# A change to a kernel

A Trainium2 kernel in raw Bass. Each change is traced through the code before it is run; then its result is given, and at the end why.

## The inputs

From the reference program:

~~~python
kernel_name = 'mk_gps_d1_gnn_r32_65b0d6'
~~~

The reference program's inputs, by name, type and shape:

~~~text
x: float32 [3125, 256]
src: int32 [53125]
dst: int32 [53125]
edge_weight: float32 [53125]
L0_gnn_W: float32 [256, 256]
L0_gnn_b: float32 [256]
L0_mix_Wqkv: float32 [768, 256]
L0_mix_ln1_g: float32 [256]
L0_mix_ln1_b: float32 [256]
L0_mix_W1: float32 [256, 256]
L0_mix_b1: float32 [256]
L0_mix_W2: float32 [256, 256]
L0_mix_b2: float32 [256]
L0_mix_ln2_g: float32 [256]
L0_mix_ln2_b: float32 [256]
L0_ffn_Wr: float32 [256, 8]
L0_ffn_br: float32 [8]
L0_ffn_W1: float32 [8, 256, 512]
L0_ffn_b1: float32 [8, 512]
L0_ffn_W2: float32 [8, 512, 256]
L0_ffn_b2: float32 [8, 256]
L0_ffn_gamma: float32 [256]
L0_ffn_beta: float32 [256]
~~~

## The kernel

This version passes the check below. Parts that the changes do not touch are left out, as marked.

~~~python
import concourse.bass as bass
from concourse import mybir
from contextlib import ExitStack, contextmanager
def gps_layer_program(nc, x, row, col, weight, gnn_wT, gnn_b, qkv_wT, ln1_g, ln1_b, mix_w1T, mix_b1,
                      mix_w2T, mix_b2, ln2_g, ln2_b, router_w, router_b, exp_w1, exp_b1, exp_w2, exp_b2,
                      ffn_g, ffn_b, out, xg_dram):
    f32, bf16, i32, u32 = mybir.dt.float32, mybir.dt.bfloat16, mybir.dt.int32, mybir.dt.uint32
    f32r = mybir.dt.float32r
    ALU, ACT, AX = mybir.AluOpType, mybir.ActivationFunctionType, mybir.AxisListType
    P = 128
    N, C = out.shape
    TILES = x.shape[0] // P
# ... lines 13 to 16 left out
    CC = C // P
# ... lines 18 to 22 left out
    EK = row.shape[1]
    GC = 13
    NG = EK // GC
    LC = 64
    assert NG * GC == EK and NG % 4 == 0 and TILES + GC + (TILES * (P - 1)) // P <= LC
    GS = 4
    SETS = NG // GS
    CH = GS * GC
    QS4, CQ = SETS // 2, 2 * CH
    assert CQ <= P and CH <= P // 2 and QS4 * TILES <= 512 and 2 * SETS * TILES + TILES <= 512 and NG // 2 * TILES <= 512
    HAND = 6
    HANDS = 3
    RC = HANDS * HAND
    ROUNDS = 2 * PAIRS
    COLS = -(-(EK + TILES - 1) // HAND) * HAND
    TAIL = COLS // HAND - ROUNDS * HANDS
    assert TAIL == 2 and COLS <= 512
    VE = P + HH
    NH = TOPK * FJ
    BLK = 2 * P
# ... lines 43 to 45 left out
    assert NBLK == PAIRS and NBLK % 2 == 0 and NH == 8
    ctx = ExitStack()
    with ctx:
        def sb(name, shape, dt=f32):
            return scope.enter_context(nc.sbuf_tensor(name, shape, dt))
        def sem(name):
            return ctx.enter_context(nc.semaphore(name))
        scope = ctx
        X = sb("X", [P, TILES * C])
# ... lines 55 to 68 left out
        iota_c = sb("iota_c", [P, COLS])
        ones = sb("ones", [P, P])
        onesb = sb("onesb", [P, P], bf16)
        before_me = sb("before_me", [P, P], bf16)
        zerosb = sb("zerosb", [P, P], bf16)
        zeros = sb("zeros", [P, P])
# ... lines 75 to 87 left out
        iota_i = sb("iota_i", [P, COLS], i32)
# ... lines 89 to 94 left out
        EROW = sb("EROW", [P, EK], i32)
        ECOL = sb("ECOL", [P, EK], i32)
        EW = sb("EW", [P, EK])
        EBI = sb("EBI", [P, EK], i32)
        EBF = sb("EBF", [P, EK], bf16)
        LANE = sb("LANE", [P, EK])
        LCOL = sb("LCOL", [P, EK])
        EPC = sb("EPC", [P, EK])
        ECOLF, EROWF, EBIGF = LCOL, LANE, sb("EBIGF", [P, EK])
        SLOT = sb("SLOT", [P, EK])
        SLOTI = EBI
        TMPI = sb("TMPI", [P, EK], i32)
        JMAP = sb("JMAP", [P, NG])
        JPAIR = sb("JPAIR", [P, NG // 2])
        OH = sb("OH", [P, TILES, EK], bf16)
        MT = sb("MT", [P, SETS, TILES, GC], bf16)
        SELJ = sb("SELJ", [P, GS, P], bf16)
        PRD = sb("PRD", [P, 2, TILES, GC])
        LH = sb("LH", [P, 4, GC, LC])
        OI = sb("OI", [P, 4, GC, P])
        GSW = sb("GSW", [P, 2, P])
        GSP = sb("GSP", [P, 2, P])
        OJ = sb("OJ", [P, 2, COLS])
# ... lines 118 to 121 left out
        PLACE = sb("PLACE", [P, GS, GC])
        MKF = sb("MKF", [P, GC])
        MK = sb("MK", [P, GC], bf16)
        J1 = sb("J1", [P, GS])
# ... lines 126 to 137 left out
        EE = sb("EE", [P, 2, SETS, GS, TILES])
        LB = sb("LB", [P, NG, TILES])
        DCB = sb("DCB", [P, NG, TILES])
# ... lines 141 to 146 left out
        CMP = sb("CMP", [P, COLS])
        scope.close()
        scope = sort_scope
        AS = sb("AS", [P, 4, GC, P])
        LD = sb("LD", [P, GC, P])
        scope.close()
        scope = until_ffn
        SW = sb("SW", [P, COLS])
        SPI = sb("SPI", [P, COLS], i32)
        SLI = sb("SLI", [P, COLS], i32)
        SLO = sb("SLO", [P, COLS])
        SIX = sb("SIX", [P, COLS], i32)
# ... lines 159 to 215 left out
        bank = [ctx.enter_context(nc.psum_tensor(f"bank{n}", [P, 512], f32)) for n in range(8)]
# ... lines 217 to 237 left out
        dve_step = sem("dve_step")
        act_step = sem("act_step")
        pool_step = sem("pool_step")
        oh_made = sem("oh_made")
        counted = sem("counted")
        cnt_ready = sem("cnt_ready")
        prefix_done = sem("prefix_done")
        tp_ready = sem("tp_ready")
        m_ready = sem("m_ready")
        dd_ready = sem("dd_ready")
        ee_ready = sem("ee_ready")
        el_done = sem("el_done")
        lb_ready = sem("lb_ready")
        ed_done = sem("ed_done")
        ed_read = sem("ed_read")
        rank_done = [sem(f"rank_done{s}") for s in range(2)]
        rank_read = [sem(f"rank_read{s}") for s in range(2)]
        bid_cmp = sem("bid_cmp")
        bid_sum = sem("bid_sum")
# ... lines 257 to 262 stand in the diff
        gs_ready = [sem(f"gs_ready{j}") for j in range(2)]
        oj_ready = [sem(f"oj_ready{j}") for j in range(2)]
        placed = [sem(f"placed{j}") for j in range(2)]
        lanes_ready = sem("lanes_ready")
        table_done = sem("table_done")
        slots_ready = sem("slots_ready")
        x_biased = sem("x_biased")
        gathered = [sem(f"gathered{h}") for h in range(HANDS)]
        sel_ready = sem("sel_ready")
        chunk_mm = [sem(f"chunk_mm{s}") for s in range(2)]
        x_added = sem("x_added")
        a_tp = sem("a_tp")
        a_xt = sem("a_xt")
        kv_done = [sem(f"kv_done{s}") for s in range(2)]
        nk_ready = sem("nk_ready")
        ek_ready = sem("ek_ready")
        ks_ready = sem("ks_ready")
        kvacc_done = sem("kvacc_done")
# ... lines 281 to 324 left out
        up_done = sem("up_done")
        gelu_done = sem("gelu_done")
        hl_ready = sem("hl_ready")
        down_done = [sem(f"down_done{s}") for s in range(2)]
        y_read = [sem(f"y_read{s}") for s in range(2)]
        w1_split = sem("w1_split")
        b2_ready = sem("b2_ready")
        res_ready = sem("res_ready")
        v3_ready = sem("v3_ready")
        rs3_ready = sem("rs3_ready")
        yo_ready = [sem(f"yo_ready{s}") for s in range(2)]
        out_done = [sem(f"out_done{s}") for s in range(2)]
        WEIGHTS_IN = 16 * 12
        block = ctx.enter_context(nc.Block())
        def tile(t):
            return bass.ds(t * C, C)
        def toks(t, n=P):
            return bass.ds(t * P, n)
# ... lines 343 to 355 stand in the diff
        def a_at(i):
            return A_PAIRS * i
        def b_at(i):
            return B_FIRST + B_PAIRS * i
        def turned_tile(t):
            return bank[t if t < 4 else 6 + t % 2][:, 0:C]
        def batch_of(t):
# ... lines 363 to 369 stand in the diff
            return m[:, bass.ds((4 * i + s) * GC, GC)].rearrange("p (k o) -> p k o", o=1).to_broadcast([P, GC, n])
        def per_row(n):
            return iota_ps[:, 0:n].rearrange("p (o m) -> p o m", o=1).to_broadcast([P, GC, n])
        class Chain:
            def __init__(self, eng, s):
                self.eng, self.s, self.n, self.local = eng, s, 0, 0
            def mark(self, ins):
                ins.then_inc(self.s, 1)
                self.n = self.n + 1
                self.local += 1
            def settle(self):
                self.eng.wait_ge(self.s, self.n)
            def link(self, ins):
                self.mark(ins)
                self.settle()
            @contextmanager
            def loop(self, trips, per, first=0):
                base = self.n
                with self.eng.Fori(first, first + trips) as i:
                    self.n, self.local = i * per + (base - first * per), 0
                    yield i
                    assert self.local == per, (self.local, per)
                self.n = base + trips * per
        @block.sync
        def _(sp):
            sp.dma_start(EROW[:, :], row).then_inc(e_in, 16)
            sp.dma_start(ECOL[:, :], col).then_inc(e_in, 16)
            sp.dma_start(EW[:, :], weight).then_inc(e_in, 16)
            for n, (lo, hi) in enumerate(X_PARTS):
                sp.dma_start(X[:, lo * C:hi * C].rearrange("p (t c) -> p t c", c=C),
# ... lines 400 to 415 left out
            with sp.Fori(0, PAIRS // 2) as h:
# ... lines 417 to 435 left out
            with sp.Fori(0, NBLK) as b:
# ... lines 437 to 442 left out
        def _(pool):
            chain = Chain(pool, pool_step)
            chain.mark(pool.iota(iota_i[:, :], pattern=[[1, COLS]], base=0, channel_multiplier=0))
            chain.mark(pool.iota(local_i[:, :], pattern=[[0, 1]], base=0, channel_multiplier=1))
            chain.settle()
# ... lines 448 to 450 left out
            for m in (ident, ones, zeros, before_me, hmask):
                chain.mark(pool.memset(m[:, :], 0.0 if m.name in ("ident", "zeros") else 1.0))
# ... lines 453 to 457 left out
            chain.settle()
            chain.mark(pool.affine_select(out=ident[:, :], in_=ident[:, :], compare_op=ALU.not_equal, fill=1.0,
                                          base=0, pattern=[[-1, P]], channel_multiplier=1))
            chain.mark(pool.affine_select(out=before_me[:, :], in_=before_me[:, :], compare_op=ALU.is_ge, fill=0.0,
# ... lines 462 to 471 left out
            for h in range(2):
# ... lines 473 to 475 left out
                for kind in range(2):
                    for u in range(2):
                        groups = TRI[:, 2 * (kind + 1) + h, u * P // 2:u * P // 2 + CH].rearrange("p (j k) -> p j k", k=GC)
                        chain.mark(pool.affine_select(out=groups, in_=groups, compare_op=ALU.is_ge, fill=0.0,
                                                      base=h * CH + kind * GC - 1, pattern=[[GC, GS], [0, GC]],
                                                      channel_multiplier=-1))
            chain.settle()
            pool.tensor_copy(iota_c[:, :], iota_i[:, :]).then_inc(pool_const, 1)
            def rank_table(n):
                pool.tensor_tensor(MT[:, n, :, :], TP[:, n, :].rearrange("p (b o) -> p b o", o=1).to_broadcast([P, TILES, GC]),
                                   MK[:, :].rearrange("p (o k) -> p o k", o=1).to_broadcast([P, TILES, GC]), ALU.mult).then_inc(m_ready, 1)
            pool.wait_ge(tp_ready, 1)
            for n in range(SETS):
                rank_table(n)
            pool.wait_ge(parts_ready, 1)
            chain.link(pool.tensor_tensor(EPC[:, :], ECOLF[:, :], EROWF[:, :], ALU.add))
            pool.tensor_tensor(EPC[:, :], EPC[:, :], EBIGF[:, :], ALU.add).then_inc(epc_ready, 1)
            pool.wait_ge(dd_ready, 1)
            first_chunk = PLACE[0:P // 2, :, 0:1].rearrange("p (o j) k -> p o j k", o=1).to_broadcast([P // 2, SETS, GS, TILES])
            for n, m in enumerate((LOFF, DD)):
                pool.tensor_tensor(EE[0:P // 2, n, :, :, :],
                                   m[0:P // 2, :, :].rearrange("p s (o b) -> p s o b", o=1).to_broadcast([P // 2, SETS, GS, TILES]),
                                   first_chunk, ALU.mult).then_inc(ee_ready, 1)
            pool.wait_ge(w_in, WEIGHTS_IN)
            chain.link(pool.tensor_tensor(L2B, L2B, GNB[:, :], ALU.add))
            for t in range(TILES):
                pool.wait_ge(xn_ready, t + 1)
                pool.tensor_tensor(X[:, tile(t)], X[:, tile(t)], L2B, ALU.add).then_inc(x_biased, 1)
            def columns_and_rows(i):
                for s in range(4):
                    pool.wait_ge(lh_ready, 4 * i + (s + 1))
# ... lines 507 to 513 stand in the diff
            columns_and_rows(0)
            with pool.Fori(1, NG // 4) as i:
                columns_and_rows(i)
            def gather(c):
                r, at = divmod(c, RC)
                k = at % HAND
                if r and k % 2 == 0:
                    pair = (c - RC) // 2
                    pool.wait_ge(chunk_mm[pair % 2], pair // 2 + 1)
                pool.indirect_dma_start(RING[:, at, :], None, xg_dram,
                                        bass.IndirectOffsetOnAxis(ap=SIX[:, c:c + 1], axis=0)
                                        ).then_inc(gathered[at // HAND], 16)
            pool.wait_ge(slots_ready, 1)
            pool.wait_ge(xg_out[0], 16 * (PAIRS // 2 + 1))
            pool.wait_ge(xg_out[1], 16 * (PAIRS // 2))
            for c in range(COLS):
                gather(c)
            def residuals(t):
                pool.wait_ge(f_tp, t + 1)
                pool.tensor_tensor(XN[:, tile(t)], XN[:, tile(t)], B2C[:, :], ALU.add).then_inc(res_ready, 1)
                pool.tensor_tensor(X[:, tile(t)], X[:, tile(t)], FB, ALU.add).then_inc(res_ready, 1)
# ... lines 535 to 547 left out
        def _(act):
# ... lines 549 to 560 left out
            def normalise(t):
                act.activation(XN[:, tile(t)], X[:, tile(t)], ACT.Identity, bias=NM[:, t:t + 1],
# ... lines 563 to 580 left out
            for t in range(TILES):
                xg_tile(t)
                if t == LB_AFTER:
                    for n in range(2):
                        act.wait_ge(el_done, n + 1)
                        act.copy(LB[:, n * NG // 2:(n + 1) * NG // 2, :],
                                 bank[6 + n][:, 0:NG // 2 * TILES].rearrange("p (g b) -> p g b", b=TILES)).then_inc(lb_ready, 1)
# ... lines 588 to 591 left out
            def lanes(i, s, other):
                if not first_of(i):
                    act.wait_ge(grp_done, 4 * i + (s - 3))
                act.wait_ge(oi_ready[other], i + s // 2)
                for k in range(GC):
                    ins = act.activation(LD[:, k, :], iota[:, :], ACT.Abs, scale=-1.0, bias=LANE[:, bass.ds((4 * i + s) * GC + k, 1)])
                chain.link(ins)
                act.activation(OI[:, s, :, :], LD[:, :, :], ACT.Relu, scale=-1.0, bias=ones[:, 0:1]).then_inc(oi_ready[s], 1)
            def evacuate(i, j):
                act.wait_ge(placed[j], i)
                for u in range(2):
                    s = 2 * j + u
                    act.wait_ge(grp_done, 4 * i + (s + 1))
                    act.copy(GSW[u * LC:(u + 1) * LC, j, :], bank[s][0:LC, 0:P])
                    ins = act.copy(GSP[u * LC:(u + 1) * LC, j, :], bank[s][LC:2 * LC, 0:P])
                ins.then_inc(gs_ready[j], 1)
            def sort_step(i):
                lanes(i, 0, 2)
                evacuate(i - 1, 1)
# ... lines 611 to 618 stand in the diff
            with chain.loop(NG // 4 - EARLY_STEPS, 2, first=EARLY_STEPS) as i:
                sort_step(i)
            evacuate(NG // 4 - 1, 1)
            for s in range(2):
                act.wait_ge(g_done[s], PAIRS + (s == 0))
            def loop_a(i, slots):
                m = len(slots)
                act.wait_ge(a_tp, i + 1)
                if i:
                    act.wait_ge(q_done, i)
                act.copy(XT[:, :, 0:m, :], bank[0][:, 0:m * C].rearrange("p (s c n) -> p c s n", c=CC, n=P)).then_inc(a_xt, 1)
                if i:
                    act.wait_ge(ks_ready, i)
                    act.wait_ge(kvacc_done, i)
                for s in slots:
                    act.wait_ge(kv_done[s], i + 1)
                    nk = act.activation(NK[:, s, :], bank[2 + s][:, 0:C], ACT.Relu, scale=-1.0)
                    if s == slots[-1]:
                        nk.then_inc(nk_ready, 1)
# ... lines 638 to 705 left out
            def ffn_normalise(ts):
                for t in ts:
                    act.wait_ge(f_rstd, batch_of(t) + 1)
                    act.activation(XN[:, tile(t)], X[:, tile(t)], ACT.Identity, bias=NM[:, t:t + 1],
# ... lines 710 to 724 left out
            act.activation(R[0:1, 1, 4:5], zeros[0:1, 0:1], ACT.Exp)
# ... lines 726 to 730 left out
            act.activation(R[0:1, 1, 5:6], zeros[0:1, 0:1], ACT.Gelu)
# ... lines 732 to 751 left out
        def _(dve):
# ... lines 753 to 756 left out
            def settle_for_aggr():
                chain.settle()
                V.memset(carrier[0:1, 0:1], 0.0)
            def mean_and_variance(lo=0, hi=TILES):
# ... lines 761 to 765 left out
                chain.settle()
                chain.mark(V.tensor_scalar(MV[:, lo:hi, 0], sd, 0.5, None, ALU.mult))
                chain.mark(V.scalar_tensor_tensor(out=rs, in0=rs, scalar=0.25, in1=rs, op0=ALU.mult, op1=ALU.mult))
                chain.settle()
                return V.scalar_tensor_tensor(out=MV[:, lo:hi, 1], in0=nm, scalar=1.0 / C, in1=rs, op0=ALU.mult, op1=ALU.add)
            def tile_statistics(t, done):
                V.bn_stats(ST[:, bass.ds(t * 6, 6)], X[:, tile(t)]).then_inc(done, 1)
            dve.wait_ge(iota_ready, 1)
            chain.link(V.tensor_scalar(local_i[:, :], local_i[:, :], LC - 1, None, ALU.bitwise_and))
            chain.link(V.tensor_copy(local_p[:, :], local_i[:, :]))
            chain.link(V.tensor_scalar(PLACE[:, :, :].rearrange("p j k -> p (j k)"), iota[:, 0:CH], local_p[:, 0:1], None, ALU.is_equal))
            chain.mark(V.tensor_reduce(MKF[:, :], PLACE[:, :, :].rearrange("p j k -> p k j"), AX.X, ALU.add))
            chain.link(V.tensor_reduce(J1[:, :], PLACE[:, :, :], AX.X, ALU.add))
            chain.mark(V.tensor_copy(MK[:, :], MKF[:, :]))
            chain.mark(V.tensor_copy(SELJ[:, :, :], J1[:, :].rearrange("p (j o) -> p j o", o=1).to_broadcast([P, GS, P])))
# ... lines 781 to 783 left out
            for b in range(TILES):
                V.tensor_scalar(OH[:, b, :], EBF[:, :], iota[:, b:b + 1], None, ALU.is_equal).then_inc(oh_made, 1)
# ... lines 786 to 791 left out
            chain.settle()
# ... lines 793 to 799 left out
            chain.settle()
            dve.wait_ge(std_ready, 1)
            chain.link(V.reciprocal(RS[:, :], SD[:, :]))
            V.scalar_tensor_tensor(out=NM[:, :], in0=MV[:, :, 0], scalar=-1.0, in1=RS[:, :],
                                   op0=ALU.mult, op1=ALU.mult).then_inc(rstd_ready, 1)
            chain.mark(V.tensor_scalar(flat2(F01I), flat2(F01I), 7, None, ALU.arith_shift_right))
            chain.mark(V.tensor_copy(NBI[:, :], NBF[:, :]))
            chain.settle()
            chain.mark(V.tensor_copy(flat2(F01), flat2(F01I)))
            chain.mark(V.tensor_scalar(NBI[:, :], NBI[:, :], 7, None, ALU.arith_shift_right))
            chain.settle()
# ... lines 811 to 813 left out
            chain.settle()
            chain.mark(V.tensor_tensor_scan(flat(LINC), flat(RS8), flat(TCH), 0.0, ALU.mult, ALU.add))
            chain.mark(V.tensor_tensor_scan(CBI[:, :], ones[:, 0:TILES], NBF[:, :], 0.0, ALU.mult, ALU.add))
            chain.settle()
            chain.mark(V.tensor_tensor(flat(LOFF), flat(LINC), flat(TCH), ALU.subtract))
            chain.mark(V.tensor_tensor(CB[:, :], CBI[:, :], NBF[:, :], ALU.subtract))
            chain.settle()
            chain.mark(V.tensor_tensor(flat(LREL), flat(LOFF), F0, ALU.subtract))
            chain.mark(V.tensor_tensor(CBD[:, :], CB[:, :], ident[:, 0:TILES], ALU.mult))
            chain.settle()
            chain.mark(V.scalar_tensor_tensor(out=flat(S0), in0=flat(LREL), scalar=float(P), in1=bank[7][:, 0:SETS * TILES],
                                              op0=ALU.mult, op1=ALU.add))
            chain.mark(V.tensor_reduce(CBP[:, :], CBD[:, :], AX.X, ALU.add))
            chain.settle()
            chain.link(V.tensor_copy(flat(S0I), flat(S0)))
            for half, mask in ((0, P - 1), (1, (LC - 1) * P)):
                rows = flat(S0I)[half * P // 2:(half + 1) * P // 2, :]
                chain.mark(V.tensor_scalar(rows, rows, mask, None, ALU.bitwise_and))
            chain.settle()
            V.tensor_copy(flat(TP), flat(S0I)).then_inc(tp_ready, 1)
            V.tensor_scalar(CMP[:, :], iota_c[:, :], CBP[:, 0:1], None, ALU.is_ge).then_inc(bid_cmp, 1)
# ... lines 835 to 838 left out
            def group_columns():
                half = NG // 2
                for n in range(2):
                    dve.wait_ge(lb_ready, n + 1)
                    dve.wait_ge(ed_done, n + 1)
                    part = slice(n * half, (n + 1) * half)
                    V.scalar_tensor_tensor(out=DCB[:, part, :].rearrange("p g b -> p (g b)"),
                                           in0=LB[:, part, :].rearrange("p g b -> p (g b)"), scalar=local_p[:, 0:1],
                                           in1=bank[6 + n][:, 0:half * TILES], op0=ALU.is_le, op1=ALU.mult).then_inc(ed_read, 1)
                dve.wait_ge(ed_read, 2)
                chain.link(V.tensor_reduce(JMAP[:, :], DCB[:, :, :], AX.X, ALU.add))
                chain.link(V.tensor_scalar(JMAP[:, :], JMAP[:, :], local_p[:, 0:1], None, ALU.add))
                for u in range(2):
                    of_u = JMAP[u * LC:(u + 1) * LC, :].rearrange("p (g u) -> p g u", u=2)[:, :, u]
                    chain.mark(V.tensor_copy(JPAIR[u * LC:(u + 1) * LC, :], of_u))
                chain.settle()
            def column_buckets():
                dve.wait_ge(bid_sum, 1)
                whole = ROUNDS * RC
                chain.link(V.tensor_scalar(BID[0:1, 0:ROUNDS, 0:RC], bank[6][0:1, 0:whole].rearrange("p (r c) -> p r c", c=RC),
                                           -1.0, float(C), ALU.add, ALU.mult))
                V.tensor_scalar(BID[0:1, ROUNDS, 0:COLS - whole], bank[6][0:1, whole:COLS],
                                -1.0, float(C), ALU.add, ALU.mult).then_inc(bid_ready, 1)
                dve.wait_ge(bid_ready, 1)
            def slot_rank(g):
                at = lambda s: bass.ds((2 * g + s) * GC, GC)
                so_far = chain.n
                for s in range(2):
# ... lines 867 to 877 stand in the diff
                chain.link(V.tensor_copy(SLOTI[:, at], SLOT[:, at]))
                chain.mark(V.tensor_scalar(TMPI[:, at], SLOTI[:, at], 7, None, ALU.arith_shift_right))
                chain.mark(V.tensor_scalar(SLOTI[:, at], SLOTI[:, at], P - 1, None, ALU.bitwise_and))
                chain.settle()
                chain.mark(V.tensor_copy(LCOL[:, at], TMPI[:, at]))
                V.tensor_copy(LANE[:, at], SLOTI[:, at]).then_inc(lanes_ready, 1)
                chain.settle()
            def local_columns(i, s):
                if not first_of(i):
# ... lines 887 to 902 stand in the diff
            def pair_operands(i, j):
                for s in (2 * j, 2 * j + 1):
                    local_columns(i, s)
                edge_lanes(i, 2 * j + 1)
                edge_weights(i, 2 * j)
                pair_columns(i, j)
            for g in range(EARLY_RANKS):
                if g == COLUMNS_AT:
                    group_columns()
                if g == BID_AT:
# ... lines 913 to 940 stand in the diff
            chain.mark(V.tensor_scalar(SLI[:, :], SPI[:, :], P - 1, None, ALU.bitwise_and))
            V.tensor_scalar(SIX[:, :], SPI[:, :], 7, None, ALU.arith_shift_right).then_inc(slots_ready, 1)
            chain.settle()
            chain.link(V.tensor_copy(SLO[:, :], SLI[:, :]))
            def targets(r, cols=RC):
                _, base = nc.values_load_multi_w_load_instructions(
                    BID[0:1, bass.ds(r, 1), 0:cols].rearrange("p a c -> p (a c)"), engines=[mybir.EngineType.DVE],
                    min_val=0, max_val=(TILES - 1) * C,
                    skip_runtime_bounds_check_because="BID counts the buckets whose first column is at or before the "
                    "column, less one: the first bucket starts at column 0, so it lies in 0 .. TILES - 1, times C")
                return base
            def select(t, k):
                at = bass.ds(t * HAND + k, 1)
                ins = V.tensor_scalar(SEL[:, t % 2, k, :], iota[:, :], SLO[:, at], SW[:, at], ALU.is_equal, ALU.mult)
                if k == HAND - 1:
                    ins.then_inc(sel_ready, 1)
            def add(base, c):
                pair, half = divmod(c, 2)
# ... lines 959 to 962 left out
                xt = X[:, bass.ds(base[c % RC], C)]
                V.tensor_tensor(xt, bank[6 + pair % 2][:, half * C:(half + 1) * C], xt, ALU.add).then_inc(x_added, 1)
            base = {}
            def columns(lo, hi):
                for c in range(2 * lo, 2 * hi):
                    t, k = divmod(c, HAND)
                    if c % RC == 0:
                        base[0] = targets(c // RC, min(RC, COLS - c))
                    add(base[0], c)
                    if t + 2 < COLS // HAND:
# ... lines 973 to 986 left out
            for i in range(PAIRS):
                p = a_at(i)
                columns(p, p + 5)
                a_feature(i, (0, 1))
                columns(p + 5, p + A_PAIRS)
            p = b_at(0)
            columns(p, p + 3)
            a_feature(PAIRS, (0,))
            dve.wait_ge(kv_summed, 1)
            for c in range(CC):
                ins = V.tensor_tensor(KVM[:, c, :], bank[4][:, c * VE:(c + 1) * VE], hmask[:, :], ALU.mult)
                ins.then_inc(kvm_ready, 1)
            def links(steps, carried=False):
                for step in steps:
# ... lines 1001 to 1003 left out
                    if carried and step is steps[-1]:
                        settle_for_aggr()
                    else:
                        chain.settle()
# ... lines 1008 to 1011 left out
            def b_attend(i, slots):
# ... lines 1013 to 1016 left out
                ps = lambda s: bank[1 + s][:, 0:CC * VE].rearrange("p (c n) -> p c n", n=VE)
                links([
                    per_s(lambda s: V.tensor_scalar(DEN[:, s, :].rearrange("p (c h) -> p c h", c=CC), ps(s)[:, :, P:VE], EPS_ATTN, None, ALU.add)),
                    per_s(lambda s: V.reciprocal(RZ[:, s, :], DEN[:, s, :])),
                    [lambda s=s, c=c: V.tensor_tensor(
                        TX[:, s, c * P:(c + 1) * P].rearrange("p (h d) -> p h d", d=HD),
                        ps(s)[:, c, 0:P].rearrange("p (h d) -> p h d", d=HD),
                        RZ[:, s, c * HH:(c + 1) * HH].rearrange("p (h o) -> p h o", o=1).to_broadcast([P, HH, HD]), ALU.mult)
# ... lines 1025 to 1029 left out
            def b_x1(i, slots):
# ... lines 1031 to 1033 left out
                V.scalar_tensor_tensor(out=NM2[:, 0:n], in0=MV2[:, 0, 0:n, 0], scalar=-1.0, in1=RS2[:, 0, 0:n],
                                       op0=ALU.mult, op1=ALU.mult).then_inc(nm1, 1)
            def b_out(i, slots):
# ... lines 1037 to 1040 left out
                for s in slots:
                    ins = V.scalar_tensor_tensor(out=TN[:, s, :], in0=bank[3 + s][:, 0:C], scalar=MV2[:, 1, s, 0:1],
                                                 in1=L2G, op0=ALU.subtract, op1=ALU.mult)
                ins.then_inc(y_used, 1)
            def b_update(i, slots, p):
# ... lines 1046 to 1050 left out
                for s in slots:
                    xt = X[:, tile(2 * i + s)]
                    ins = V.scalar_tensor_tensor(out=xt, in0=TN[:, s, :], scalar=RS2[:, 1, s:s + 1], in1=xt,
                                                 op0=ALU.mult, op1=ALU.add)
                chain.link(ins)
            columns(p + 3, p + 6)
            b_attend(0, (0, 1))
            columns(p + 6, p + 8)
            b_x1(0, (0, 1))
            columns(p + 8, p + B_PAIRS)
            def b_step(i, before=None):
                p = b_at(i)
                columns(p, p + 3)
                b_attend(i, (0, 1))
                columns(p + 3, p + 5)
                b_x1(i, (0, 1))
                if before is not None:
                    b_update(before, (0, 1), p + 5)
                columns(p + 5, p + B_PAIRS)
# ... lines 1070 to 1074 left out
            columns(p, p + 3)
            b_attend(PAIRS, (0,))
            columns(p + 3, p + 5)
            b_x1(PAIRS, (0,))
            b_update(PAIRS - 2, (0, 1), p + 5)
            columns(p + 5, p + 8)
            b_out(PAIRS - 1, (0, 1))
            columns(p + 8, p + 10)
            b_update(PAIRS - 1, (0, 1), p + 10)
            columns(p + 10, p + 13)
            b_out(PAIRS, (0,))
            columns(p + 13, p + 15)
            b_update(PAIRS, (0,), p + 15)
            columns(p + 15, COLS // 2)
# ... lines 1089 to 1095 left out
            def batch_rstd(n):
# ... lines 1097 to 1099 left out
                V.scalar_tensor_tensor(out=NM[:, lo:hi], in0=MV[:, lo:hi, 0], scalar=-1.0, in1=RS[:, lo:hi],
                                       op0=ALU.mult, op1=ALU.mult).then_inc(f_rstd, 1)
# ... lines 1102 to 1106 left out
            dve.wait_ge(x_added, COLS)
# ... lines 1108 to 1123 left out
            chain.link(V.tensor_reduce(NMS[:, :], NM[:, 0:TILES - 1], AX.X, ALU.add))
# ... lines 1125 to 1127 left out
            V.tensor_scalar(MEANR[:, :], bank[4][0:1, 0:C], 1.0 / N, None, ALU.mult).then_inc(mean_ready, 1)
# ... lines 1129 to 1134 left out
            chain.link(V.tensor_reduce(R[0:1, 1, 0:1], R[0:1, 0, :], AX.X, ALU.max))
            V.tensor_scalar(R[0:1, 10, :], R[0:1, 0, :], R[0:1, 1, 0:1], None, ALU.subtract).then_inc(r_shift, 1)
            def over_sum(dst, width, n):
                dve.wait_ge(r_exp, n)
                chain.link(V.tensor_reduce(R[0:1, 1, 1:2], R[0:1, 11, 0:width], AX.X, ALU.add))
                chain.link(V.reciprocal(R[0:1, 1, 2:3], R[0:1, 1, 1:2]))
                return V.tensor_scalar(dst, R[0:1, 11, 0:width], R[0:1, 1, 2:3], None, ALU.mult)
            chain.link(over_sum(R[0:1, 2, :], NE, 1))
            chain.link(V.tensor_scalar(R[0:1, 3, :], R[0:1, 2, :], float(N), 1.0, ALU.mult, ALU.max))
            chain.link(V.reciprocal(R[0:1, 4, :], R[0:1, 3, :]))
            chain.link(V.tensor_scalar(R[0:1, 5, :], R[0:1, 4, :], CAPACITY, 1.0, ALU.mult, ALU.min))
            chain.link(V.tensor_tensor(R[0:1, 6, :], R[0:1, 2, :], R[0:1, 5, :], ALU.mult))
# ... lines 1147 to 1168 left out
            chain.settle()
# ... lines 1170 to 1172 left out
            chain.settle()
            low_w1(1).then_inc(w1_split, 1)
            def scale_w2():
# ... lines 1176 to 1179 left out
                for e in range(TOPK):
                    chain.mark(V.tensor_scalar(FW2[:, e * FJ:(e + 1) * FJ, :], FW2[:, e * FJ:(e + 1) * FJ, :], WB[:, e:e + 1], None, ALU.mult))
                chain.settle()
                chain.link(V.tensor_copy(W2H[:, :, :], FW2[:, :, :]))
                V.tensor_tensor(W2L[:, :, :], FW2[:, :, :], W2H[:, :, :].bitcast(f32), ALU.subtract).then_inc(w2_scaled, 1)
            def mix_b2():
                dve.wait_ge(b2_in, 16 * TOPK)
                chain.link(V.tensor_scalar(B2C[:, :], FB2[:, 0, :], WB[:, 0:1], None, ALU.mult))
                V.scalar_tensor_tensor(out=B2C[:, :], in0=FB2[:, 1, :], scalar=WB[:, 1:2], in1=B2C[:, :],
                                       op0=ALU.mult, op1=ALU.add).then_inc(b2_ready, 1)
# ... lines 1190 to 1204 left out
            def out_norm(b, s):
                chain.mark(V.scalar_tensor_tensor(out=YN[:, s, :], in0=Y[:, s, :], scalar=MV3[:, s, 0:1], in1=FG,
                                                  op0=ALU.subtract, op1=ALU.mult))
                dve.wait_ge(rs3_ready, 2 * b + (s + 1))
                dve.wait_ge(out_done[s], b * 16)
                chain.settle()
                V.scalar_tensor_tensor(out=YO[:, s, :], in0=YN[:, s, :], scalar=RS3[:, s:s + 1], in1=X[:, tile(2 * b + s)],
                                       op0=ALU.mult, op1=ALU.add).then_inc(yo_ready[s], 1)
# ... lines 1213 to 1239 left out
        def _(pe):
# ... lines 1241 to 1250 left out
            for b in range(TILES):
                pe.wait_ge(oh_made, b + 1)
                for s in range(QS4):
                    ins = T.matmul(bank[6][0:CQ, s * TILES + b:s * TILES + b + 1], OH[:, b, s * CQ:(s + 1) * CQ], onesb[:, 0:1],
# ... lines 1255 to 1275 left out
            for h in range(2):
                T.matmul(of_sets[:, h, :, :], TRI[0:CQ, h, :], CNT[0:CQ, :, :], **add)
                for kind in range(2):
                    T.matmul(of_groups[:, kind, h, :, :], TRI[0:CQ, 2 * (kind + 1) + h, :], CNT[0:CQ, :, :], **add)
            for s in range(QS4):
                T.matmul(bank[4][:, NQ01:NQ01 + TILES], onesb[0:CQ, :], CNT[0:CQ, s, :], **add)
            for s in range(QS4 - 1):
                lo, n = 2 * (s + 1), SETS - 2 * (s + 1)
                sets = CNT[0:CQ, s:s + 1, :].to_broadcast([CQ, n, TILES])
                for kind in range(2):
                    at = (kind * SETS + lo) * TILES
                    T.matmul(bank[4][:, at:at + n * TILES], onesb[0:CQ, :], sets, **add)
                T.matmul(bank[7][:, lo * TILES:SETS * TILES], onesb[0:CQ, :], sets, **add)
            T.matmul(bank[4][:, 0:NQ01 + TILES], zerosb[0:CQ, :], any_row(NQ01 + TILES), start=False, stop=True)
            T.matmul(bank[7][:, 0:SETS * TILES], zerosb[0:CQ, :], any_row(SETS * TILES), start=False, stop=True).then_inc(prefix_done, 1)
            def rank(g):
                pe.wait_ge(m_ready, 2 * g // GS + 1)
                for s in range(2):
# ... lines 1294 to 1302 stand in the diff
                    if n:
                        pe.wait_ge(lb_ready, half + 1)
                    T.matmul(bank[6 + half][:, 0:NG // 2 * TILES], ones[0:P // 2, :],
                             EE[0:P // 2, n, half * SETS // 2:(half + 1) * SETS // 2, :, :].rearrange("p s j b -> p (s j b)"),
                             start=True, stop=True).then_inc(done, 1)
            def bucket_of_columns():
                pe.wait_ge(bid_cmp, 1)
                pe.wait_ge(ed_read, 2)
                T.matmul(bank[6][0:1, 0:COLS], ones[0:TILES, 0:1], CMP[0:TILES, :], start=True, stop=True).then_inc(bid_sum, 1)
            pe.wait_ge(gw_in, 16)
            transpose_xn(0)
            transpose_xn(1)
            ranked = 0
            for t in range(TILES):
                xg_tile(t)
                if t == EL_AFTER:
                    spread(0, el_done)
                if t == ED_AFTER:
                    spread(1, ed_done)
                if t == BID_AFTER:
                    bucket_of_columns()
                while ranked < min(EARLY_RANKS, RANKS_PER_TILE[0] * (t + 1) // RANKS_PER_TILE[1]):
                    rank(ranked)
                    ranked += 1
            pe.wait_ge(bid_ready, 1)
# ... lines 1328 to 1333 stand in the diff
                for k in range(GC):
                    ins = T.matmul(bank[s][:, 0:P], AS[:, s, k, :], OI[:, s, k, :], start=(k == 0), stop=(k == GC - 1))
                ins.then_inc(grp_done, 1)
            def place(i, j):
                pe.wait_ge(gs_ready[j], i + 1)
                pe.wait_ge(oj_ready[j], i + 1)
                T.matmul(bank[6][:, 0:COLS], GSW[:, j, :], OJ[:, j, :], start=False, stop=False, skip_group_check=True)
                T.matmul(bank[7][:, 0:COLS], GSP[:, j, :], OJ[:, j, :], start=False, stop=False, skip_group_check=True).then_inc(placed[j], 1)
            def sort_step(i):
                group(i, 0)
                group(i, 1)
                place(i - 1, 1)
# ... lines 1346 to 1361 stand in the diff
            T.matmul(bank[7][:, 0:COLS], zeros[:, :], iota_c[:, :], start=False, stop=True).then_inc(table_done, 1)
            def pairs(lo, hi):
                for pair in range(lo, hi):
                    t, j = divmod(pair, PER)
                    r, h = divmod(t, HANDS)
                    if j == 0:
                        pe.wait_ge(sel_ready, t + 1)
                        pe.wait_ge(gathered[h], r * (16 * HAND) + 16 * HAND)
                    if pair >= 2:
                        pe.wait_ge(x_added, 2 * (pair - 1))
                    for u in range(2):
                        k = 2 * j + u
                        ins = T.matmul(bank[6 + pair % 2][:, u * C:(u + 1) * C], SEL[:, t % 2, k, :], RING[:, h * HAND + k, :],
                                       start=True, stop=True)
                    ins.then_inc(chunk_mm[pair % 2], 1)
            pe.wait_ge(w_in, WEIGHTS_IN)
            pe.wait_ge(slots_ready, 1)
            T.matmul(bank[4][:, 0:CC * VE], zeros[:, :], iota_c[:, 0:CC * VE], start=True, stop=False)
# ... lines 1380 to 1421 left out
            T.matmul(bank[4][:, 0:CC * VE], zeros[:, :], iota_c[:, 0:CC * VE], start=False, stop=True).then_inc(kv_summed, 1)
# ... lines 1423 to 1488 left out
            pairs(p + 11, COLS // 2)
# ... lines 1490 to 1495 left out
            def scaled_sum(n):
                lo, hi = BATCHES[n]
                pe.wait_ge(f_rstd, n + 1)
                for t in range(lo, hi):
                    rows = P if t < TILES - 1 else LAST
                    T.matmul(bank[4][0:1, 0:C], RS[0:rows, t:t + 1], X[0:rows, tile(t)], start=(t == 0), stop=False)
            def stay_busy(into, times):
                for _ in range(times):
                    T.matmul(into[:, 0:COLS], zeros[:, :], iota_c[:, :], start=True, stop=True)
# ... lines 1505 to 1528 left out
            def up(b, n, width):
                s = n % UPS
                e, j = divmod(n, FJ)
                f, at = slice(j * P, (j + 1) * P), bass.ds(b * BLK, width)
# ... lines 1533 to 1536 left out
                products(bank[s][:, 0:width], [(W1H[:, e, c, f], W1L[:, e, c, f], QH[:, c, at], QL[:, c, at])
                                                   for c in range(CC)]).then_inc(up_done, 1)
            def down(b, par, u):
# ... lines 1540 to 1542 left out
                rows = slice(u * P, (u + 1) * P)
# ... lines 1544 to 1568 left out
def kernel(**inputs):
# ... lines 1570 to 1579 left out
    def edges(a):
        flat = _np.zeros(128 * chunks, a.dtype)
        flat[:n_edges] = a
        return flat.reshape(128, chunks)
    xp = _np.zeros((tiles * 128, c), x.dtype)
# ... lines 1585 to 1611 left out
~~~

## The check

Each version is built for the chip and then run in the instruction-level simulator with its race detector on. The run must end, and the outputs must be finite and agree with the reference within bounds. A version can fail by a data race, a semaphore race, a deadlock, NaN or inf, wrong values, a read of memory that it has not written, or a refusal by the build. The simulator fills memory that was never written with NaN and refuses most reads of bytes that still belong to an earlier tile.

## Change 1, to the kernel above

~~~diff
--- before.py
+++ after.py
@@ -257,6 +257,7 @@
         bid_ready = sem("bid_ready")
         lh_ready = sem("lh_ready")
         as_ready = sem("as_ready")
+        as1_ready = sem("as1_ready")
         ap_ready = sem("ap_ready")
         oi_ready = [sem(f"oi_ready{s}") for s in range(4)]
         grp_done = sem("grp_done")
@@ -343,13 +344,16 @@
         X_PARTS = ((0, TILES // 2), (TILES // 2, TILES))
         BATCHES = ((0, 6), (6, 14), (14, 22), (22, TILES))
         AHEAD = 8
-        EL_AFTER, LB_AFTER, ED_AFTER, COLUMNS_AT, BID_AFTER, BID_AT = 6, 8, 9, 7, 13, 10
+        EL_AFTER, LB_AFTER, ED_AFTER, COLUMNS_AT, BID_AFTER, BID_AT = 6, 8, 9, 7, 12, 9
         RANKS_PER_TILE = (2, 3)
-        EARLY_RANKS = 12
+        EARLY_RANKS = 10
         EARLY_STEPS = EARLY_RANKS // 2
-        assert 4 * EARLY_STEPS == 2 * EARLY_RANKS
-        def rank_bank(g, s):
-            return bank[(4 if g < EARLY_RANKS else 6) + s]
+        EARLY_GROUPS = 2 * EARLY_RANKS
+        LATE_AHEAD = ((0, 1, 2, 3), (4, 5, None, 6), (None, 7, None, 8), (None, 9, 10, 11))
+        LATE_TURNS = len(LATE_AHEAD)
+        assert 4 * EARLY_STEPS == EARLY_GROUPS and EARLY_GROUPS + 12 == NG and LATE_TURNS < EARLY_STEPS
+        W_PS = (NG - 4) * GC
+        assert P + W_PS <= 512
         A_PAIRS, B_PAIRS, PER = 8, RC // 2, HAND // 2
         B_FIRST = A_PAIRS * PAIRS
         assert B_FIRST + B_PAIRS * PAIRS + 6 <= COLS // 2
@@ -363,7 +367,7 @@
             return next(n for n, (lo, hi) in enumerate(BATCHES) if lo <= t < hi)
         def with_block(b):
             return [t for t in (AHEAD + 2 * b, AHEAD + 2 * b + 1) if t < TILES]
-        iota_ps, ew_ps = bank[4][:, 0:P], bank[5][:, 0:EK]
+        iota_ps, ew_ps = bank[4][:, 0:P], bank[4][:, P:P + W_PS]
         def first_of(i):
             return isinstance(i, int) and i == 0
         def per_chunk(m, i, s, n):
@@ -507,7 +511,7 @@
                     if not first_of(i):
                         pool.wait_ge(grp_done, 4 * i + (s - 3))
                     columns = pool.tensor_tensor(AS[:, s, :, LC:2 * LC], LH[:, s, :, :], per_chunk(EPC, i, s, LC), ALU.mult)
-                    if s % 2:
+                    if s % 2 and not (first_of(i) and s == 1):
                         columns = pool.tensor_tensor(AS[:, s, :, 0:LC], LH[:, s, :, :], per_chunk(EW, i, s, LC), ALU.mult)
                     columns.then_inc(ap_ready, 1)
             pool.wait_ge(epc_ready, 1)
@@ -611,8 +615,8 @@
                 lanes(i, 2, 0)
                 evacuate(i, 0)
             lanes(0, 1, 2)
-            lanes(0, 2, 1)
             evacuate(0, 0)
+            act.wait_ge(oi_ready[1], 1)
             with chain.loop(EARLY_STEPS - 1, 2, first=1) as i:
                 sort_step(i)
             act.wait_ge(lanes_ready, 2)
@@ -867,11 +871,20 @@
                     dve.wait_ge(rank_done[s], g + 1)
                     if g:
                         dve.wait_ge(dve_step, so_far - 1 + s)
-                    V.tensor_tensor(PRD[:, s, :, :], rank_bank(g, s)[:, 0:TILES * GC].rearrange("p (b k) -> p b k", k=GC),
+                    V.tensor_tensor(PRD[:, s, :, :], bank[4 + s][:, 0:TILES * GC].rearrange("p (b k) -> p b k", k=GC),
                                     OH[:, :, at(s)], ALU.mult).then_inc(rank_read[s], 1)
                 for s in range(2):
                     dve.wait_ge(rank_read[s], g + 1)
                     chain.mark(V.tensor_reduce(SLOT[:, at(s)], PRD[:, s, :, :].rearrange("p b k -> p k b"), AX.X, ALU.add))
+            def late_rank(q):
+                n, G = EARLY_RANKS + q, EARLY_GROUPS + q
+                at = slice(G * GC, (G + 1) * GC)
+                chain.settle()
+                dve.wait_ge(rank_done[1], n + 1)
+                V.tensor_tensor(PRD[:, G % 2, :, :], bank[5][:, 0:TILES * GC].rearrange("p (b k) -> p b k", k=GC),
+                                OH[:, :, at], ALU.mult).then_inc(rank_read[1], 1)
+                dve.wait_ge(rank_read[1], n + 1)
+                chain.mark(V.tensor_reduce(SLOT[:, at], PRD[:, G % 2, :, :].rearrange("p b k -> p k b"), AX.X, ALU.add))
             def slots_of(lo, hi):
                 at = slice(lo * GC, hi * GC)
                 chain.settle()
@@ -887,16 +900,22 @@
                     dve.wait_ge(ap_ready, 4 * i + (s - 3))
                     if s % 2 == 0:
                         dve.wait_ge(as_ready, 2 * i + (s // 2 - 1))
+                    if s == 1 and isinstance(i, int) and i == 1:
+                        dve.wait_ge(as1_ready, 1)
                 V.tensor_tensor(LH[:, s, :, :], per_row(LC), per_chunk(LCOL, i, s, LC), ALU.is_equal).then_inc(lh_ready, 1)
             def edge_lanes(i, s):
                 if not first_of(i):
                     dve.wait_ge(grp_done, 4 * i + (s - 3))
                 V.tensor_tensor(OI[:, s, :, :], per_row(P), per_chunk(LANE, i, s, P), ALU.is_equal).then_inc(oi_ready[s], 1)
+            def second_weights():
+                dve.wait_ge(lh_ready, 2)
+                V.tensor_tensor(AS[:, 1, :, 0:LC], LH[:, 1, :, :], per_chunk(ew_ps, 0, 1, LC), ALU.mult).then_inc(as1_ready, 1)
             def edge_weights(i, s):
+                at = i if not isinstance(i, int) else i % (NG // 4 - 1)
                 dve.wait_ge(lh_ready, 4 * i + (s + 1))
                 if not first_of(i):
                     dve.wait_ge(grp_done, 4 * i + (s - 3))
-                V.tensor_tensor(AS[:, s, :, 0:LC], LH[:, s, :, :], per_chunk(ew_ps, i, s, LC), ALU.mult).then_inc(as_ready, 1)
+                V.tensor_tensor(AS[:, s, :, 0:LC], LH[:, s, :, :], per_chunk(ew_ps, at, s, LC), ALU.mult).then_inc(as_ready, 1)
             def pair_columns(i, j):
                 dve.wait_ge(placed[j], i)
                 V.tensor_scalar(OJ[:, j, :], iota_c[:, :], JPAIR[:, bass.ds(2 * i + j, 1)], None, ALU.is_equal).then_inc(oj_ready[j], 1)
@@ -913,28 +932,40 @@
                     column_buckets()
                 slot_rank(g)
             chain.mark(V.tensor_copy(iota_ps, iota[:, :]))
-            chain.mark(V.tensor_copy(ew_ps, EW[:, :]))
+            chain.mark(V.tensor_copy(ew_ps, EW[:, 0:W_PS]))
             dve.wait_ge(epc_ready, 1)
-            slots_of(0, 2 * EARLY_RANKS)
+            slots_of(0, EARLY_GROUPS)
             dve.wait_ge(lanes_ready, 1)
             local_columns(0, 0)
             edge_lanes(0, 0)
             edge_weights(0, 0)
             local_columns(0, 1)
-            slot_rank(EARLY_RANKS)
+            second_weights()
+            late_rank(0)
             local_columns(0, 2)
+            edge_lanes(0, 2)
+            edge_weights(0, 2)
+            late_rank(1)
             local_columns(0, 3)
-            edge_weights(0, 2)
             edge_lanes(0, 3)
+            late_rank(2)
             pair_columns(0, 0)
-            for g in range(EARLY_RANKS + 1, NG // 2):
-                slot_rank(g)
-            slots_of(2 * EARLY_RANKS, NG)
             pair_columns(0, 1)
+            for i, (first, second) in ((1, (3, 4)), (2, (5, 6)), (3, (7, 8)), (4, (9, 10))):
+                late_rank(first)
+                pair_operands(i, 0)
+                late_rank(second)
+                pair_operands(i, 1)
+            late_rank(11)
+            slots_of(EARLY_GROUPS, NG)
             dve.wait_ge(lanes_ready, 2)
-            with dve.Fori(1, NG // 4) as i:
+            with dve.Fori(LATE_TURNS + 1, NG // 4 - 1) as i:
                 pair_operands(i, 0)
                 pair_operands(i, 1)
+            dve.wait_ge(as_ready, 2 * (NG // 4 - 1))
+            chain.link(V.tensor_copy(ew_ps[:, 0:4 * GC], EW[:, W_PS:EK]))
+            pair_operands(NG // 4 - 1, 0)
+            pair_operands(NG // 4 - 1, 1)
             dve.wait_ge(table_done, 1)
             chain.mark(V.tensor_copy(SW[:, :], bank[6][:, 0:COLS]))
             chain.link(V.tensor_copy(SPI[:, :], bank[7][:, 0:COLS]))
@@ -1294,9 +1325,16 @@
                     G = 2 * g + s
                     if g:
                         pe.wait_ge(rank_read[s], g)
-                    ps = rank_bank(g, s)[:, 0:TILES * GC]
+                    ps = bank[4 + s][:, 0:TILES * GC]
                     T.matmul(ps, before_me[:, :], OH[:, :, G * GC:(G + 1) * GC], start=True, stop=False)
                     T.matmul(ps, SELJ[:, G % GS, :], MT[:, G // GS, :, :], start=False, stop=True).then_inc(rank_done[s], 1)
+            def late_rank(q):
+                G = EARLY_GROUPS + q
+                pe.wait_ge(m_ready, G // GS + 1)
+                pe.wait_ge(rank_read[1], EARLY_RANKS + q)
+                ps = bank[5][:, 0:TILES * GC]
+                T.matmul(ps, before_me[:, :], OH[:, :, G * GC:(G + 1) * GC], start=True, stop=False)
+                T.matmul(ps, SELJ[:, G % GS, :], MT[:, G // GS, :, :], start=False, stop=True).then_inc(rank_done[1], 1)
             def spread(n, done):
                 pe.wait_ge(ee_ready, n + 1)
                 for half in range(2):
@@ -1328,6 +1366,8 @@
             def group(i, s):
                 if s % 2 == 0:
                     pe.wait_ge(as_ready, 2 * i + (s // 2 + 1))
+                if s == 1 and first_of(i):
+                    pe.wait_ge(as1_ready, 1)
                 pe.wait_ge(ap_ready, 4 * i + (s + 1))
                 pe.wait_ge(oi_ready[s], i + 1)
                 pe.wait_ge(gs_ready[s // 2], i)
@@ -1346,16 +1386,18 @@
                 group(i, 2)
                 group(i, 3)
                 place(i, 0)
-            rank(EARLY_RANKS)
-            for s in range(4):
-                group(0, s)
-                if EARLY_RANKS + 1 + s < NG // 2:
-                    rank(EARLY_RANKS + 1 + s)
-            for s in range(2):
-                pe.wait_ge(rank_read[s], NG // 2)
-                T.matmul(bank[6 + s][:, 0:COLS], zeros[:, :], iota_c[:, :], start=True, stop=False)
-            place(0, 0)
-            with pe.Fori(1, NG // 4) as i:
+            for i in range(LATE_TURNS):
+                for s in range(4):
+                    if i == 0 and s == 3:
+                        for n in range(2):
+                            T.matmul(bank[6 + n][:, 0:COLS], zeros[:, :], iota_c[:, :], start=True, stop=False)
+                    if LATE_AHEAD[i][s] is not None:
+                        late_rank(LATE_AHEAD[i][s])
+                    group(i, s)
+                    if i and s == 1:
+                        place(i - 1, 1)
+                place(i, 0)
+            with pe.Fori(LATE_TURNS, NG // 4) as i:
                 sort_step(i)
             place(NG // 4 - 1, 1)
             T.matmul(bank[6][:, 0:COLS], zeros[:, :], iota_c[:, :], start=False, stop=True)
~~~

### Trace

1. Hunks in order.
   - New semaphore `as1_ready`.
   - Constants: `EARLY_RANKS` 12→10, `BID_AFTER`/`BID_AT` 12/9, table `LATE_AHEAD`, `W_PS`; `rank_bank` removed.
   - `ew_ps` moves from bank 5 to bank 4, columns P onward.
   - Pool skips the weight product for (i=0, s=1).
   - ACT drops `lanes(0, 2, 1)` and adds a wait on `oi_ready[1]`.
   - DVE `slot_rank` reads `bank[4 + s]`; new `late_rank` uses bank 5, `rank_done[1]`, `rank_read[1]`.
   - DVE `local_columns`, `second_weights` and `edge_weights` use `as1_ready` and a folded weight index.
   - DVE main order: late ranks are interleaved with sort turns 0 to 4, and the weights are reloaded before the last turn.
   - PE `rank` uses banks 4/5; new `late_rank`; `group` waits on `as1_ready`; new loop over `LATE_TURNS`.

2. Constants. `EARLY_GROUPS` = 20 and the assert `EARLY_GROUPS + 12 == NG` give NG = 32, EK = 416, SETS = 8 and NG//4 = 8. `EARLY_STEPS` is 5 and `LATE_TURNS` is 4. `W_PS` = 28·13 = 364, and 128 + 364 = 492 fits one bank of 512 fp32. TILES = 25 satisfies the tail assert: COLS = 444, 74 hands less 72 is 2.

3. Early ranks. PE issues `rank` up to 2(t+1)//3: after t=11 ranks 0..7 are issued, and rank 9 comes at t=14. `bucket_of_columns` at t=12 needs `ed_read` 2, from `group_columns` before `slot_rank(7)`. Only ranks 0..6 must precede that, and `spread(1)` ran at t=9. DVE's `column_buckets` before `slot_rank(9)` waits `bid_sum`, which comes at t=12. No cycle here.

4. Bank 4 as constant store. Does PE still write bank 4 when DVE copies `iota_ps` and `ew_ps` there? The last PE write is `rank(9)`, s=0. DVE waited `rank_done[0]` ≥ 10 before reading it, and waited `rank_read[0]` ≥ 10 before the reduce. Late ranks use bank 5 only, and groups use banks 0..3. The Trainium skill allows VectorE at most one PSUM tensor input; `late_rank` pairs bank 5 with SBUF `OH`, and `second_weights` pairs `ew_ps` with SBUF `LH`. Legal.

5. Weights for (0,1). Pool now increments `ap_ready` on the EPC product alone. DVE `second_weights` waits `lh_ready` ≥ 2, the increment of `local_columns(0, 1)`, writes `AS[:, 1, :, 0:LC]` and raises `as1_ready`. PE `group(0, 1)` waits for it. Pool's turn 1 overwrite waits `grp_done` ≥ 2, behind that group. The reuse of `LH[1]` is guarded by `dve.wait_ge(as1_ready, 1)` at i=1, a Python int there. Closed.

6. OI buffers. With ACT's `lanes(0, 2, 1)` gone, who makes OI[2] for turn 0? DVE `edge_lanes(0, 2)`. ACT `lanes(1, 2, 0)` waits `grp_done` ≥ 3, and `group(0, 2)` waited `oi_ready[2]` ≥ 1, so the two incrementers are ordered. For LD, the last reader before the loop is the Relu of `lanes(0, 1, 2)`; `act.wait_ge(oi_ready[1], 1)` covers it.

7. Banks 6 and 7. The zeroing matmuls now stand before `late_rank(3)`. `bid_ready` ≥ 1 and `ed_read` ≥ 2 were waited earlier, and late ranks no longer use these banks, so the removed `rank_read` waits protected nothing here. `place(0, 0)` follows in PE order.

8. Late rank counts. Early reads leave `rank_read[1]` = 10. DVE `late_rank(q)` raises it to 11+q. PE `late_rank(q)` waits `rank_read[1]` ≥ 10+q, the completion of DVE's late read q−1. The matching `rank_done[1]` ≥ 11+q is consistent. `chain.settle()` before each product protects `PRD[:, G % 2]`.

9. Turn 0. PE: late 0, group(0,0), late 1, group(0,1), late 2, group(0,2), late 3, group(0,3), place(0,0). DVE reaches late reads 0, 1 and 2 without waiting on any `placed`. PE late 3 needs count 13, DVE's late 2. `oj_ready[0]` comes from `pair_columns(0, 0)`, whose wait is `placed[0]` ≥ 0. Turn 0 runs.

10. Turn 1, row (4, 5, None, 6). Late 4 needs DVE late 3, which follows only the two `pair_columns` of turn 0. Late 5 needs DVE late 4, after `pair_operands(1, 0)`; its `pair_columns` needs `placed[0]` ≥ 1, already given by place(0,0). place(0,1) follows group(1,1). Late 6 needs DVE late 5, after `pair_operands(1, 1)` and `placed[1]` ≥ 1, given. Runs.

11. Turn 2, row (None, 7, None, 8). Late 7 needs DVE late 6, after `pair_operands(2, 0)` and `placed[0]` ≥ 2, given by place(1,0). Late 8 needs DVE late 7, first of the i=3 entry, after `placed[1]` ≥ 2, given by place(1,1). Runs.

12. Turn 3, row (None, 9, 10, 11). Late 9 needs DVE late 8, after `placed[0]` ≥ 3, given by place(2,0). place(2,1) then follows group(3,1). Late 10 needs count 20, DVE late 9, after `pair_operands(3, 1)` with `placed[1]` ≥ 3, given. Then group(3,2).
    Does late 11, before group(3,3), also find its read done? It waits `rank_read[1]` ≥ 21, which only DVE `late_rank(10)` supplies. In the entry `(4, (9, 10))` DVE runs late 9, `pair_operands(4, 0)`, then late 10. The last line of `pair_operands(4, 0)` is `pair_columns(4, 0)`, with `dve.wait_ge(placed[0], 4)`.

13. Who raises `placed[0]` to 4? `place(0,0)`, `place(1,0)` and `place(2,0)` give 3; the fourth is `place(3, 0)`. In PE's code that stands after the s loop of turn 3, behind late 11 and group(3,3). No other line increments `placed[0]`. PE therefore waits for 21 before `place(3, 0)`, and DVE waits for `place(3, 0)` before it can produce 21. `place` runs on the same PE stream, so that stream's wait cannot be passed.

14. Remaining places. `edge_weights` folds i=7 to 0, matching the reload of `EW[:, W_PS:EK]` into `ew_ps[:, 0:4 * GC]`, behind `as_ready` ≥ 14. ACT's later loop starts at i=5 after `lanes_ready` 2. These are consistent but lie beyond the stop.

15. Nothing printed before turn 3 shows a race or a bad read. The cycle between PE `late_rank(11)` and DVE `pair_columns(4, 0)` holds on every schedule: PE holds at `rank_read[1]` = 20 and DVE at `placed[0]` = 3. The forecast is a deadlock.

Verdict before the run: it deadlocks (chance of passing: 3 in 100).

### Result

The version deadlocked.

~~~text
DeadlockException: Deadlock detected!
simulate(): machine quiescent with 12 timeline(s) still parked — deadlock:
  Core 0: DVE waits for PE, PE waits for DVE.
  The program has branches, so an instruction said to be still to come may never run.
  Core 0: DVE is stuck at I-4171 (TensorScalarPtr, kernel.py:921): placed0 (Sem162) is 3 and must be >= 4. PE I-10805 (Matmult, kernel.py:1381) would add 1, but comes 18 instructions after I-10784, where PE is stuck; 1 more instruction would add to it.
  Core 0: PE is stuck at I-10784 (Matmult, kernel.py:1336): rank_read1 (Sem145) is 20 and must be >= 21. DVE I-4174 (TensorTensor, kernel.py:884) would add 1, but comes 2 instructions after I-4171, where DVE is stuck; 1 more instruction would add to it.
  Core 0: PL is stuck at I-362 (RegisterAlu, just before kernel.py:513): lh_ready (Sem149) is 18 and must be >= 19. DVE I-4179 (TensorTensor, kernel.py:905) would add 1, but comes 5 instructions after I-4171, where DVE is stuck; 9 more instructions would
~~~

## Trying a fix

Steps 12 and 13 found it: `rank_read1` at 20 of 21 stops PE at `late_rank(11)`, and `placed0` at 3 of 4 stops DVE at `pair_columns(4, 0)`. A repair must issue `place(3, 0)` before late rank 11; this leaves DVE's order alone.

~~~diff
--- before.py
+++ after.py
@@ -350,5 +350,5 @@
         EARLY_STEPS = EARLY_RANKS // 2
         EARLY_GROUPS = 2 * EARLY_RANKS
-        LATE_AHEAD = ((0, 1, 2, 3), (4, 5, None, 6), (None, 7, None, 8), (None, 9, 10, 11))
+        LATE_AHEAD = ((0, 1, 2, 3), (4, 5, None, 6), (None, 7, None, 8), (None, 9, 10, None))
         LATE_TURNS = len(LATE_AHEAD)
         assert 4 * EARLY_STEPS == EARLY_GROUPS and EARLY_GROUPS + 12 == NG and LATE_TURNS < EARLY_STEPS
@@ -1398,4 +1398,5 @@
                         place(i - 1, 1)
                 place(i, 0)
+            late_rank(11)
             with pe.Fori(LATE_TURNS, NG // 4) as i:
                 sort_step(i)
~~~

`place(3, 0)` now precedes the wait for 21, so DVE finishes `pair_columns(4, 0)` and late read 10. `pair_columns(4, 1)` then needs `place(3, 1)`, which `sort_step(4)` issues without DVE late read 11. Rank order, bank 5 and semaphore totals stay as they were. The remaining risk is a fault beyond the stop, in the weight reload or the later loops, or a race that the deadlock hid. Chance of passing: 87 in 100.

The patched version passed the check.

The run confirms that the cycle was the fault and that nothing behind it fails the check; the patched version was not run on a chip. The patch cures the fault and keeps every wait, giving up only late rank 11's position ahead of `group(3, 3)`. The cause's "A repair must issue `place(3, 0)` before late rank 11" is too strong: DVE's `late_rank(10)` could instead move before `pair_operands(4, 0)`.

## Why change 1 failed

Each engine issues its own stream in program order, so a wait cannot be met by something behind it. Before the change PE issued every rank before `place(0, 0)`, and DVE read every rank before its first wait for a positive `placed` count. A chip would hang as well (not run): the Trainium skill's page on debugging hangs lists unsatisfiable semaphore waits as a cause.

The trace in hindsight. The forecast was right, by the real cause: steps 12, 13 and 15 found the pair and its values. Step 13 is false where it says "No other line increments `placed[0]`"; `place(i, 0)` in PE's `sort_step` also does, for turns 4 to 7, but later on the same stream, so the finding stands. The counts in steps 8 to 12 recompute. TILES = 25 in step 2 leans on the definition of `PAIRS`, which is left out; the deadlock does not use it. The first result settles that turns 0 to 2 run through, as steps 9 to 11 said. The patched version's pass supports steps 4 to 7, whose lines it leaves alone, and step 14, which lay beyond the stop, as far as the simulator sees.

To carry over. When work is interleaved by hand across engines, find for each wait the call whose increment brings the count to its value, and check that this call does not stand behind, on its own engine, a wait for something that the waiter supplies, directly or through other engines, only after its own wait. Do it for the last row of the table as well, which is the one that failed here.
